# A change to a kernel

A Trainium2 kernel in raw Bass. Each change is traced through the code before it is run; then its result is given, and at the end why.

## The inputs

From the reference program:

~~~python
kernel_name = 'mk_seq_postln_d2_jaxref_r8_1966e7'
~~~

The reference program's inputs, by name, type and shape:

~~~text
L0_attn_x: float32 [16, 256, 128]
L0_attn_wq: float32 [128, 128]
L0_attn_wk: float32 [128, 128]
L0_attn_wv: float32 [128, 128]
L0_attn_wo: float32 [128, 128]
L0_ffn_Wfc_s: float32 [128, 512]
L0_ffn_bfc_s: float32 [512]
L0_ffn_Wproj_s: float32 [512, 128]
L0_ffn_bproj_s: float32 [128]
L0_ffn_Wr: float32 [128, 8]
L0_ffn_Wfc: float32 [8, 128, 512]
L0_ffn_bfc: float32 [8, 512]
L0_ffn_Wproj: float32 [8, 512, 128]
L0_ffn_bproj: float32 [8, 128]
L1_attn_Wq: float32 [128, 1024]
L1_attn_bq: float32 [1024]
L1_attn_Wk: float32 [128, 1024]
L1_attn_bk: float32 [1024]
L1_attn_Wv: float32 [128, 1024]
L1_attn_bv: float32 [1024]
L1_attn_Wo: float32 [1024, 128]
L1_attn_bo: float32 [128]
L1_ffn_ln_gamma: float32 [128]
L1_ffn_ln_beta: float32 [128]
L1_ffn_fc1_q: int32 [128, 512]
L1_ffn_fc1_scales: float32 [1, 512]
L1_ffn_fc1_bias: float32 [512]
L1_ffn_fc2_q: int32 [512, 128]
L1_ffn_fc2_scales: float32 [4, 128]
L1_ffn_fc2_bias: float32 [128]
~~~

## The kernel

This version passes the check below. Parts that the changes do not touch are left out, as marked.

~~~python
from contextlib import ExitStack
import numpy as np
import concourse.bass as bass
from concourse import mybir
F32 = mybir.dt.float32
BF16 = mybir.dt.bfloat16
F16 = mybir.dt.float16
U32 = mybir.dt.uint32
F32R = mybir.dt.float32r
I32 = mybir.dt.int32
ALU = mybir.AluOpType
ACT = mybir.ActivationFunctionType
AX = mybir.AxisListType
P = 128
D = 128
B, S = 16, 256
# ... lines 17 to 34 left out
UNITS = 12
# ... lines 36 to 50 left out
class Batch:
    def __init__(self, quad, rem, of=4, total=B):
        self.quad, self.rem, self.of, self.total = quad, rem, of, total
# ... lines 54 to 56 left out
    def count(self, per, k=0):
        return self.quad * (self.of * per) + (self.rem * per + k)
    def fixed(self):
        return isinstance(self.quad, int)
    def index(self):
        return self.of * self.quad + self.rem if self.fixed() else None
    def valid(self):
        return not self.fixed() or 0 <= self.index() < self.total
# ... lines 65 to 98 left out
def early(b):
    return b.fixed() and b.index() < 2
# ... lines 101 to 115 left out
def build(nc, t):
    ctx = ExitStack()
    with ctx:
# ... lines 119 to 122 left out
        bank = [ctx.enter_context(nc.psum_tensor(f"bank{i}", [P, 512], F32)) for i in range(8)]
# ... lines 124 to 141 left out
        identb = sb("identb", [P, P], BF16)
# ... lines 143 to 221 left out
        beat = sb("beat", [P, UNITS + 1])
        xn = sb("xn", [P, TBK, D])
        with ExitStack() as stage1:
# ... lines 225 to 227 left out
            ET = sb1("ET", [P, UNITS, 512])
            w1 = sb1("w1", [P, EXP, HID])
        with ExitStack() as stage2:
# ... lines 231 to 241 left out
            spare = sb2("spare", [P, 8192 + UNITS * 512 - ARENA2 - 2 * BLK - EXP * HID - 4 * P - HID - ROUTED * TCOLS // 2])
# ... lines 243 to 246 left out
        ET3 = sb("ET3", [P, UNITS, 512])
# ... lines 248 to 254 left out
        probs, ge, wt, sel1, sel2, prb2 = (piece2(NT * NE).rearrange("p (n e) -> p n e", e=NE) for _ in range(6))
        gmax, gsum, grec, top1, top2, wmax, wmax2, tsum, trec = (piece2(NT) for _ in range(9))
        chosen = piece2(NT * NE // 2, BF16)
        cnt = piece2(NE * (NT + 1)).rearrange("p (e n) -> p e n", e=NE)
        before = piece2(NE * (NT + 1)).rearrange("p (e n) -> p e n", e=NE)
        fill, tend, tbase, sbase = (piece2(NE) for _ in range(4))
# ... lines 261 to 288 left out
        xn2, base4, yo = (piece4(2 * BLK).rearrange("p (r t d) -> p r t d", r=2, d=D) for _ in range(3))
# ... lines 290 to 293 left out
        vepsz, rstdz, meanz, offsetz, minus = (pieceW(TBK) for _ in range(5))
# ... lines 295 to 301 left out
        w_in = sem("w_in")
# ... lines 303 to 321 left out
        max_taken = sem("max_taken")
# ... lines 323 to 420 left out
        def _(sp):
            def load_block(now):
                b = now.plus(AHEAD + 2)
                if now.fixed() and now.index() < 0:
                    wait(sp, vp_done, b.index() - 3)
                else:
                    sp.wait_ge(sc_ready, now.count(UNITS, UNITS))
# ... lines 428 to 430 left out
                src = t["xT"][:, at:at + S] if b.fixed() else t["xT"][:, bass.ds(at, S)]
# ... lines 432 to 439 left out
            for dst, name in ((identb, "identb"), (maskb, "maskb"), (identf, "identf")):
                sp.dma_start(dst[:, :], t[name]).then_inc(w_in, 16)
            for lo in (0, 64):
                sp.dma_start(stack[lo + KST:lo + KST + NS, :, 1, :, :].rearrange("p r h t -> p r (h t)"),
                             t["ones"]).then_inc(w_in, 16)
# ... lines 445 to 485 left out
            sp.wait_ge(sc_ready, UNITS * B)
            sp.wait_ge(max_ready, UNITS * B)
# ... lines 488 to 517 left out
        def _(pe):
# ... lines 519 to 522 left out
            def project(b):
                x = xb[:, b.rem, :]
                if b.fixed():
# ... lines 526 to 543 left out
            def max_pair(b, p):
                first = max_bank(b, p)
                if b.fixed() and b.index() == 0 and p == 0:
                    pe.wait_ge(w_in, 80)
                if p == 0:
                    pe.wait_ge(stack_in[b.rem], (b.quad + 1) * 96)
                wait(pe, max_taken, b.count(UNITS, 2 * p - (2 if early(b) else 0)))
# ... lines 551 to 563 left out
                for side in range(2):
                    diag = bank[first + side][:, :].rearrange("p (h k) -> p h k", k=keys)[:, :, keys - P:keys]
                    nc.tensor.matmul(diag, identb[:, :], maskb[:, None, :].to_broadcast([P, len(heads), P]),
                                     start=False, stop=True, skip_group_check=True).then_inc(max_ready, 1)
            def score_pair(b, p):
                if p == 0:
                    pe.wait_ge(max_in[b.rem], (b.quad + 1) * 32)
                    if b.fixed() and b.index() == 0:
                        pe.wait_ge(max_taken, 2 * UNITS)
                wait(pe, exp_done, b.count(UNITS, 2 * p))
# ... lines 574 to 578 left out
                k0 = P if u == 2 else 0
                n_q = S - k0
                for n in range(len(heads)):
                    for side in range(2):
                        rows, hp = head_rows(pair[side][n], KST + NS)
                        last = nc.tensor.matmul(bank[side][:, n * n_q:(n + 1) * n_q],
                                                stack[rows, b.rem, 1, hp, k0:k0 + P], stack[rows, b.rem, 0, hp, k0:S],
                                                start=(n == 0), stop=True, skip_group_check=True)
                        if n == len(heads) - 1:
                            last.then_inc(sc_ready, 1)
            def weigh_values(b, g):
                pe.wait_ge(sel_done, b.count(UNITS, 6 * (g // 2) + 5 + g % 2))
                if g == 0:
                    pe.wait_ge(v_copied, b.count(1, 1))
                if g % 2 == 0:
                    wait(pe, av_copied, b.count(2, g // 2 - 1))
                out = bank[4 + g // 2][:, (g % 2) * S:(g % 2 + 1) * S]
                v = V0[:, b.rem]
                for r in range(HG):
                    h = HG * g + r
                    q = slice(VW * r, VW * (r + 1))
                    nc.tensor.matmul(out[q, :], v[:, 0, h, :], ET[:, 3 * g + r // 2, (r % 2) * S:(r % 2 + 1) * S],
                                     start=(g % 2 == 0), stop=False, skip_group_check=True)
                for r in range(HG):
                    h = HG * g + r
                    q = slice(VW * r, VW * (r + 1))
                    last = nc.tensor.matmul(out[q, P:S], v[:, 1, h, :], ET[:, 3 * g + 2, r * P:(r + 1) * P],
                                            start=False, stop=True, skip_group_check=True)
                last.then_inc(av_ready, 1)
            def transpose_values(b, a):
                pe.wait_ge(av_copied, b.count(2, a + 1))
                if a == 0:
                    pe.wait_ge(rope_read, b.plus(5).count(2, 2) if b.plus(5).valid() else 2 * B)
                else:
                    pe.wait_ge(v_copied, b.plus(4).count(1, 1) if b.plus(4).valid() else B)
                    if not b.plus(2).valid():
                        pe.wait_ge(ln_step, b.count(5, -4))
                for g in range(2):
                    for i in range(TPB):
                        at = (i * 2 + g) * P
                        last = nc.tensor.transpose(bank[7 - a][:, at:at + P],
                                                   av0[:, a, g * S + i * P:g * S + (i + 1) * P], identf[:, :])
                last.then_inc(avT_ready, 1)
            def transpose_max(b):
                pe.wait_ge(nm_step, b.count(4, 4))
                wait(pe, ln_step, b.count(5, -14))
                if b.fixed():
                    wait(pe, v_copied, min(b.index() + 2, B))
                ps = bank[6][:, 0:S // 2].bitcast(BF16)
                for i in range(TPB):
                    last = nc.tensor.transpose(ps[:, i * P:(i + 1) * P],
                                               nmp[:, i].rearrange("p s h -> p (s h)"), identb[:, :])
                last.then_inc(nmt_ready, 1)
            def transpose_att(b):
                pe.wait_ge(att_done, b.count(2, 2))
                wait(pe, xT_copied, b.count(1, 0))
                for i in range(TPB):
                    last = nc.tensor.transpose(bank[7][:, i * P:(i + 1) * P], att0[:, i, :], identf[:, :])
                last.then_inc(attT_ready, 1)
            def out_project(b):
                pe.wait_ge(attT_copied, b.count(1, 1))
                for i in range(TPB):
                    last = nc.tensor.matmul(bank[6][:, i * D:(i + 1) * D], attT0[:, i * P:(i + 1) * P], a0[:, 5, :],
                                            start=True, stop=True)
                last.then_inc(wo_ready, 1)
            def transpose_norm(b):
                pe.wait_ge(xn_done, b.count(1, 1))
                if b.plus(1).valid():
                    pe.wait_ge(att_done, b.count(2, 3))
                else:
                    pe.wait_ge(attT_copied, B)
                for i in range(TPB):
                    last = nc.tensor.transpose(bank[7][:, i * P:(i + 1) * P], xn[:, i, :], identf[:, :])
                last.then_inc(xT_ready, 1)
            def route(first, end):
                if first == 0:
                    pe.wait_ge(wr_in, 48)
                    pe.wait_ge(max_taken, B * UNITS)
                pe.wait_ge(xT_copied, -(-end // TPB))
                for i in range(first, end):
# ... lines 659 to 668 stand in the diff
                        max_pair(nxt2, p)
                    if p == 0:
                        if nxt.valid():
                            transpose_max(nxt)
                        if prev.valid():
                            weigh_values(prev, 2)
                            weigh_values(prev, 3)
                    if p == 1 and n.valid():
                        project(n)
                    if p == 2:
                        if values.valid():
                            project_values(values)
                        if prev.valid():
                            transpose_values(prev, 0)
                    if p == 3 and prev.valid():
                        transpose_values(prev, 1)
                    if p == 4:
                        if prev2.valid():
                            transpose_norm(prev2)
                        if now.valid():
                            weigh_values(now, 0)
                    if p == 5:
                        if prev.valid():
                            transpose_att(prev)
                        if now.valid():
                            weigh_values(now, 1)
                        if prev.valid():
                            out_project(prev)
                    if b.fixed() and b.index() == B - 1:
                        early = NT - 4 * TPB
                        route(early * p // 6, early * (p + 1) // 6)
            pe.wait_ge(a0_in, 16)
            over_heads(pe, step)
            last_b = Batch(0, B - 1).plus(0)
            weigh_values(last_b, 2)
            weigh_values(last_b, 3)
            transpose_values(last_b, 0)
            transpose_norm(Batch(0, B - 2).plus(0))
            transpose_values(last_b, 1)
            route(NT - 4 * TPB, NT - 2 * TPB)
            transpose_att(last_b)
            out_project(last_b)
            route(NT - 2 * TPB, NT - TPB)
            transpose_norm(last_b)
            route(NT - TPB, NT).then_inc(route_ready, 1)
            pe.wait_ge(exp_done, B * UNITS)
            pe.wait_ge(av_copied, 2 * B)
            pe.wait_ge(ln_step, 5 * B)
            def shared_bank(n):
                return bank[(4 if n < FRONT else 6) + n % 2]
            def shared_up(n):
                pe.wait_ge(xp_done, 2 * n + 2)
                if n == 0:
                    pe.wait_ge(w1_fined, 1)
                if n == FRONT:
                    pe.wait_ge(t_gelu, TILES)
                    pe.wait_ge(t_hT, TILES)
                    pe.wait_ge(y_done, TILES)
                halves = xp_tail if n == FRONT + 1 else xp
                for c in range(HC):
                    wait(pe, sgelu_done, n * HC + c - 3)
                    if (n, c) == (0, 2):
                        pe.wait_ge(gate_step, 2)
                    for k, (v, u) in enumerate(PRODUCTS):
                        w = ws_fine[:, c * P:(c + 1) * P] if v else w1_coarse[:, NE, c * P:(c + 1) * P]
                        last = nc.tensor.matmul(bank[c][:, :], w, halves[:, u, :],
                                                start=(k == 0), stop=(k == 2))
                    last.then_inc(sup_ready, 1)
            def shared_down(n):
                pe.wait_ge(sgelu_done, n * HC + HC)
                wait(pe, sacc_done, n - 1)
                if n == 0:
                    pe.wait_ge(brow_in, 32)
                for i in range(TBK):
                    out = shared_bank(n)[:, i * D:(i + 1) * D]
                    nc.tensor.matmul(out, ones_b[:, :], shared_row, start=True, stop=False,
                                     skip_group_check=True)
                    for c in range(HC):
                        last = nc.tensor.matmul(out, hidS[:, n % 2, c, i * P:(i + 1) * P], w2[:, NE, c, :],
                                                start=False, stop=(c == HC - 1), skip_group_check=True)
# ... lines 749 to 825 left out
            def transpose_sum(b):
                pe.wait_ge(c_xn, b.count(1, 1))
                if not b.fixed() or b.index() >= 2:
# ... lines 829 to 833 left out
            def project3(b, j):
# ... lines 835 to 842 left out
                ps = bank[j % 2]
                x = xt3[:, b.rem % 2]
                if j < 8:
                    for k in range(2):
                        for n, (v, u) in enumerate(PRODUCTS):
                            last = nc.tensor.matmul(ps[:, k * S:(k + 1) * S], wqkv[v][:, k, j * P:(j + 1) * P],
                                                    x[:, u, :], start=(n == 0), stop=(n == 2))
                else:
                    if b.fixed() and b.index() == 0 and j == 8:
                        pe.wait_ge(wv_fine, 1)
                    i, half = divmod(j - 8, 2)
                    for n, (v, u) in enumerate(PRODUCTS):
                        last = nc.tensor.matmul(ps[:, :], x[:, u, i * P:(i + 1) * P],
                                                wqkv[v][:, 2, half * 512:(half + 1) * 512], start=(n == 0), stop=(n == 2))
                last.then_inc(p3_ready, 1)
            def scores3(b, i):
                half, _, u, pairs = unit3(2 * i)
                pe.wait_ge(relu_done, b.count(16, 2 * pairs[-1] + 2))
                wait(pe, s3_taken, b.count(UNITS, 2 * i))
# ... lines 862 to 870 left out
            def weigh3(b, g):
                pe.wait_ge(s3_taken, b.count(UNITS, 6 * (g // 2) + 6))
# ... lines 873 to 875 left out
                wait(pe, c_copied, min(b.index() + (3 if g >= 2 else 2), B) if b.fixed() else b.count(1, 3 if g >= 2 else 2))
# ... lines 877 to 909 left out
            def cosformer(b, beside={}):
                nxt, prev = b.plus(1), b.plus(-1)
                for i in range(UNITS // 2):
# ... lines 913 to 988 left out
        def _(dve):
# ... lines 990 to 999 left out
            def pass_on():
                nc.vector.tensor_copy(beat[:, UNITS:UNITS + 1], mhalf[:, 0:1])
# ... lines 1002 to 1007 left out
            def take_max(b, i):
                g, u = paired(i)
                dve.wait_ge(max_ready, b.count(UNITS, i + 1))
# ... lines 1011 to 1016 left out
                nc.vector.tensor_reduce(out, bank[max_bank(b, i // 2) + i % 2][:, :].rearrange("p (h k) -> p h k", k=keys),
                                        axis=AX.X, op=ALU.max, negate=True).then_inc(max_taken, 1)
            def split_max(b):
                dve.wait_ge(max_taken, b.count(UNITS, UNITS))
# ... lines 1021 to 1028 left out
            def normalise(b, a):
# ... lines 1030 to 1036 left out
                nc.vector.tensor_tensor(half, av[:, :, 0:DK0].rearrange("p (t h) d -> p t h d", t=TPB),
                                        rden[:, a].rearrange("p (t h) d -> p t h d", t=TPB)
                                        .to_broadcast([P, TPB, H0 // 2, DK0]), op=ALU.mult).then_inc(att_done, 1)
            def residual(b):
# ... lines 1041 to 1043 left out
                x = X[:, at:at + TPB, :] if b.fixed() else X[:, bass.ds(at, TPB), :]
# ... lines 1045 to 1063 left out
            def step(b):
                nxt2, prev, prev2, n = b.plus(2), b.plus(-1), b.plus(-2), b.plus(AHEAD)
                for p in range(UNITS // 2):
# ... lines 1067 to 1088 left out
            def every(ap):
                return ap.rearrange("p (n o) -> p n o", o=1).to_broadcast([P, NT, NE])
            logits = bank[2][:, 0:NT * NE].rearrange("p (n e) -> p n e", e=NE)
            ranks = rank[:, None, 0:NE].to_broadcast([P, NT, NE])
            dve.wait_ge(sc_ready, UNITS * B)
            dve.wait_ge(max_ready, UNITS * B)
# ... lines 1095 to 1135 left out
            def give_slots():
# ... lines 1137 to 1145 left out
                slotted(nc.vector.tensor_tensor(more, total.to_broadcast([P, NE, NT]),
                                                full[:, None, :].to_broadcast([P, NE, NT]), op=ALU.is_gt))
# ... lines 1148 to 1152 left out
                slotted(nc.vector.tensor_tensor(place, place, sbase[:, None, :].to_broadcast([P, NT, NE]), op=ALU.add))
# ... lines 1154 to 1161 left out
            def give_experts():
                slotted(nc.vector.tensor_tensor(past, iota_t.rearrange("p (t o) -> p t o", o=1).to_broadcast([P, TCOLS, 7]),
                                                tend[:, None, 0:7].to_broadcast([P, TCOLS, 7]), op=ALU.is_ge))
                slotted(nc.vector.tensor_reduce(tabf, past, axis=AX.X, op=ALU.add))
                nc.vector.tensor_copy(tab[:, :], tabf).then_inc(tab_ready, 1)
            def mark(q):
                k0 = q * PER
                n0 = k0 % NT
                def of_tokens(ap, w):
                    return ap[:, None, :].to_broadcast([P, w, PER])
# ... lines 1172 to 1209 left out
            def add_experts(b):
                slot = b.rem % 2
                at = b.count(TPB)
                g = gsel[:, :, at:at + TPB] if b.fixed() else gsel[:, :, bass.ds(at, TPB)]
# ... lines 1214 to 1217 left out
                for i in range(TPB):
                    x = X[:, at + i, :] if b.fixed() else X[:, bass.ds(at + i, 1), :].rearrange("p o d -> p (o d)")
# ... lines 1220 to 1251 left out
            def add_bias3(b, u):
                dve.wait_ge(p3_ready, b.count(UNITS, u + 9))
# ... lines 1254 to 1259 left out
            def weight3(b, j):
                dve.wait_ge(s3_ready, b.count(UNITS, j + 1))
# ... lines 1262 to 1268 left out
                nc.vector.tensor_tensor(ET3[:, j, :].rearrange("p (h q) -> p h q", h=shape[1]),
                                        bank[2 + j % 2][:, :].rearrange("p (h q) -> p h q", h=shape[1]),
                                        tab[:, None, :].to_broadcast(shape), op=ALU.mult).then_inc(s3_taken, 1)
# ... lines 1272 to 1292 left out
            def residual3(b):
                dve.wait_ge(o3_ready, b.count(1, 1))
                at = b.count(TPB)
                x = X[:, at:at + TPB, :] if b.fixed() else X[:, bass.ds(at, TPB), :]
# ... lines 1297 to 1300 left out
                nc.vector.tensor_tensor(yres[:, 0:TPB, :], yres[:, 0:TPB, :],
                                        bo[:, None, :].to_broadcast([P, TPB, D]), op=ALU.add).then_inc(ln3_step, 1)
# ... lines 1303 to 1309 left out
            def apply3(b):
                dve.wait_ge(rstd3_step, b.count(2, 2))
                at = b.count(TPB)
                for i in range(TPB):
                    x = X[:, at + i, :] if b.fixed() else X[:, bass.ds(at + i, 1), :].rearrange("p o d -> p (o d)")
# ... lines 1315 to 1317 left out
            def cosformer(b, beside={}):
                nxt, prev, prev2 = b.plus(1), b.plus(-1), b.plus(-2)
                for j in range(UNITS):
# ... lines 1321 to 1413 left out
        def _(act):
            def load_rows(b):
                at = b.count(TPB)
                src = t["x"].rearrange("(n p) d -> p n d", p=P)
                if b.fixed():
# ... lines 1419 to 1433 left out
            def load_later(b):
                if b.fixed():
                    if b.index() == -1:
                        act.dma_start(b1[:, :, :], t["b1"]).then_inc(w1_in, 16)
                    if b.index() in LATER:
                        load_expert(LATER[b.index()])
# ... lines 1440 to 1443 left out
            def exponentials(b, i):
                g, u = paired(i)
                act.wait_ge(sc_ready, b.count(UNITS, i + 1))
# ... lines 1447 to 1470 left out
            def copy_tokens(b):
                act.wait_ge(xT_ready, b.count(1, 1))
                at = b.count(S)
                x = XT[:, at:at + S] if b.fixed() else XT[:, bass.ds(at, S)]
# ... lines 1475 to 1479 left out
            def step(b):
                nxt, prev, prev2 = b.plus(1), b.plus(-1), b.plus(-2)
                values, n = b.plus(AHEAD - 1), b.plus(AHEAD)
                for i in range(UNITS):
# ... lines 1484 to 1510 left out
            act.wait_ge(max_ready, UNITS * B)
# ... lines 1512 to 1543 left out
            def copy_sum(b):
                act.wait_ge(c_xT, b.count(1, 1))
                at = b.count(S)
                x = XT[:, at:at + S] if b.fixed() else XT[:, bass.ds(at, S)]
                nc.scalar.activation(x, bank[4][:, 0:S], ACT.Copy).then_inc(c_copied, 1)
            def cosformer(b, beside={}):
# ... lines 1550 to 1554 left out
                for j in range(UNITS):
                    if j in beside:
                        beside[j]()
                    if j < 8 and nxt.valid():
                        act.wait_ge(p3_ready, nxt.count(UNITS, j + 1))
                        if j == 0:
                            wait(act, s3_ready, nxt.count(UNITS, -UNITS))
# ... lines 1562 to 1602 left out
            act.wait_ge(s3_ready, UNITS * B)
# ... lines 1604 to 1615 left out
        def _(pool):
# ... lines 1617 to 1626 left out
            def select(b, i):
                g, u = paired(i)
                pool.wait_ge(exp_done, b.count(UNITS, i + 1))
# ... lines 1630 to 1640 left out
            def keep(b):
                pool.wait_ge(xn_done, b.count(1, 1))
                at = b.count(TPB)
                x = X[:, at:at + TPB, :] if b.fixed() else X[:, bass.ds(at, TPB), :]
# ... lines 1645 to 1655 left out
            def step(b):
                prev2, n = b.plus(-2), b.plus(AHEAD)
                if b.fixed() and b.index() == B - 5:
                    split_bias()
                for i in range(UNITS):
# ... lines 1661 to 1692 left out
            pool.wait_ge(sc_ready, UNITS * B)
            pool.wait_ge(max_ready, UNITS * B)
# ... lines 1695 to 1734 left out
            def fetch_experts(b):
                slot = b.rem % 2
                at = b.count(TPB)
                mine = slotu[:, :, at:at + TPB] if b.fixed() else slotu[:, :, bass.ds(at, TPB)]
                wait(pool, c_step, b.count(9, -12) if not b.fixed() or b.index() >= 2 else 0)
# ... lines 1740 to 1752 left out
            def keep_sum(b):
                pool.wait_ge(c_xn, b.count(1, 1))
                at = b.count(TPB)
                x = X[:, at:at + TPB, :] if b.fixed() else X[:, bass.ds(at, TPB), :]
                nc.gpsimd.tensor_copy(x, xn[:, 0:TPB, :]).then_inc(c_kept, 1)
            def cosformer(b):
                nxt2, prev = b.plus(2), b.plus(-1)
                if nxt2.valid():
                    fetch_experts(nxt2)
                    finish_sum(nxt2)
                    wait(pool, p3_ready, nxt2.count(UNITS, -UNITS))
# ... lines 1764 to 1766 left out
                    x = XT[:, at:at + S] if nxt2.fixed() else XT[:, bass.ds(at, S)]
# ... lines 1768 to 1778 left out
            def twice(n):
# ... lines 1780 to 1783 left out
                nc.gpsimd.tensor_tensor(base4[:, n % 2], base4[:, n % 2], half_bias[:, None, :].to_broadcast([P, TBK, D]),
# ... lines 1785 to 1798 left out
            nc.gpsimd.tensor_tensor(half_bias, fb2[:, :], mhalf[:, 0:1].to_broadcast([P, D]), op=ALU.mult).then_inc(bias_step, 1)
# ... lines 1800 to 1820 left out
def constants():
# ... lines 1822 to 1846 left out
    return {"rope": rope, "identf": np.eye(P, dtype=np.float32), "identb": np.eye(P).astype(bf16), "maskb": mask,
# ... lines 1848 to 1879 left out
~~~

## The check

Each version is built for the chip and then run in the instruction-level simulator with its race detector on. The run must end, and the outputs must be finite and agree with the reference within bounds. A version can fail by a data race, a semaphore race, a deadlock, NaN or inf, wrong values, a read of memory that it has not written, or a refusal by the build. The simulator fills memory that was never written with NaN and refuses most reads of bytes that still belong to an earlier tile. The race detector takes semaphore waits and drains, with what follows from them, as order. Queue order serves between TensorE's matmuls and transposes, except in the row-tile case below; on another engine it does not order a compute instruction's write after an earlier compute instruction's read, whatever the distance. It also counts as data races, when nothing orders them, two engines on one PSUM bank and 32-partition quadrant, reads included; two matmuls from different row tiles of one tiling mode into one bank and quadrant; and two Pool instructions in which different Q7 cores both read or both write the same 16 partitions, the cores being counted from each operand's start partition. A wait on an engine's compute instruction covers its earlier compute instructions. Most reads of SBUF or PSUM bytes last written under another tensor's name are refused, padding included.

## Change 1, to the kernel above

~~~diff
--- before.py
+++ after.py
@@ -659,10 +659,20 @@
                     last = nc.tensor.matmul(bank[2][:, i * NE:(i + 1) * NE], XT[:, i * P:(i + 1) * P], wr[:, :],
                                             start=True, stop=True)
                 return last
+            def keep_on(ps, count):
+                unit = identb[:, None, :].to_broadcast([P, 4, P])
+                for _ in range(count):
+                    nc.tensor.matmul(ps[:, :].rearrange("p (r n) -> p r n", r=4), identb[:, :], unit, start=True, stop=True)
             def step(b):
                 now, nxt, nxt2, prev, prev2 = b, b.plus(1), b.plus(2), b.plus(-1), b.plus(-2)
                 values, n = b.plus(AHEAD - 1), b.plus(AHEAD)
+                if b.fixed() and b.index() in (-2, -1):
+                    keep_on(bank[5], 36 if b.index() == -2 else 8)
+                if b.fixed() and b.index() == B - 2:
+                    pe.wait_ge(max_taken, B * UNITS)
                 for p in range(UNITS // 2):
+                    if b.fixed() and b.index() >= B - 2:
+                        keep_on(bank[3], 2)
                     if now.valid():
                         score_pair(now, p)
                     if nxt2.valid():
~~~

### Trace

1. The hunks in order.
 - A helper `keep_on(ps, count)` is added. It issues `count` TensorE matmuls with stationary `identb[:, :]` and moving `identb` broadcast to [P, 4, P], writing all 512 columns of one bank.
 - `step` at index -2 or -1 calls it first: 36 or 8 matmuls into `bank[5]`.
 - `step` at index B - 2 = 14 gains `pe.wait_ge(max_taken, B * UNITS)`, value 192.
 - Each of the six `p` passes at index 14 and up starts with two matmuls into `bank[3]`.
 - No increment, allocation or tag is added.

2. Operand legality. `identb` is `sb("identb", [P, P], BF16)`, so the stationary operand is 128x128. The moving operand is 4 x 128 = 512 columns, and the output is 512 fp32 = 2048 bytes, exactly one bank. The Trainium skill's PSUM page sets that as the limit. The broadcast steps 0 in a later dim only, so partitions still come from dim 0. Legal.

3. Is bank 5 free at steps -2 and -1? `out = bank[4 + g // 2]` puts `weigh_values` g = 2, 3 there, guarded by `prev.valid()`, so first in step 1. Transposes use `bank[7 - a]` and `bank[6]`. The body of `max_bank` is left out. However, early blocks may run one pair ahead (`2 * p - 2`), and `score_pair(0, 0)` waits `max_taken >= 2 * UNITS` before writing banks 0 and 1, so the second early pair fits banks 0 and 1. On that reading nothing else touches bank 5 then. The later `start=(g % 2 == 0)` clears the written bits left set, so no residue is added.

4. Bank 3 at steps 14 and 15. Can DVE still read it through `take_max`? PE issues `max_pair(nxt2, p)`; the last valid one is block 15 in step 13. There are 16 * 12 = 192 `max_ready` increments, and each reduce gives one `max_taken`. The new wait at 192 therefore covers every max read before the first bank 3 write. `route` writes `bank[2]`, and step 15 follows step 14 on the same queue. Closed by the added wait.

5. Can that wait hang? At that point PE has issued all of step 13, including every `max_pair`. DVE needs those 192 units and whatever PE issued up to step 13. No printed line makes block 15's reduce need a PE product of step 14. The previous code waits for the same value at `route(0, ...)` in step 15. DVE's step lines 1067 to 1088 are left out; nothing printed makes a cycle.

6. Later users of bank 3: `shared_up` writes `bank[c]`, also on TensorE, with `start=(k == 0)`. `weight3` reads `bank[2 + j % 2]` much later, after `s3_ready`. Queue order and those waits cover it.

7. Who writes `identb`, and does PE know when? SP issues `sp.dma_start(dst[:, :], t[name]).then_inc(w_in, 16)` for `identb`, `maskb`, `identf` (48), then two `ones` transfers (80). The printed PE wait is `if b.fixed() and b.index() == 0 and p == 0: pe.wait_ge(w_in, 80)`, inside `max_pair`.

8. Trace step -2: `nxt2` is block 0. The first statement after the names is `keep_on(bank[5], 36)`, which reads `identb` twice per matmul. Only then comes the `p` loop, and in it `max_pair(0, 0)` with its wait for 80. So 36 matmuls precede the wait.

9. Could an earlier step carry the wait? `transpose_values(prev)` waits on block `b.plus(5)` after `project(n)`, which gives `AHEAD` = 4, so steps -4 and -3 plausibly run `project(0)`, `project(1)` and `project_values(0)`. `transpose_max` and `weigh_values` are not valid there. Before `over_heads` PE waits only `a0_in >= 16`, a different semaphore. The projection bodies, lines 526 to 543, are left out. The printed line puts the `w_in` wait at the first printed `identb` matmul, where it would be needless had PE already taken it.

10. Does another wait imply it? The Trainium skill's DMA page says completions are not ordered between DMAs even of one issuer, and only a semaphore's full increment shows that data landed. `a0_in` or an x load of block 0 or 1, which SP issues ahead of `identb`, says nothing of it. A chain through DVE would need DVE to have learned, by its own wait or through another engine, that the `identb` load is complete, and no printed line shows that.

11. Form of the failure: the small `identb` load may land in time in the simulator, because two projection steps precede, so a read of unwritten bytes is only possible. The missing order between the DMA write and the PE read exists on every schedule. `bank[5]` contents are discarded, so values would not suffer.

12. Ranking: the unordered `identb` read at step -2 comes first, with an unwritten read as its timing-dependent variant. Bank 3 and the added wait hold on the printed lines. The forecast is a data race between the `identb` load and `keep_on`, with the left-out projection lines as the remaining doubt.

Verdict before the run: it fails with a data race (chance of passing: 27 in 100).

### Result

The version failed with a data race.

~~~text
RaceCondition: Single-core race (core 0)
READ(identb) without proper synchronization with prior op WRITE(identb) that updates w_in to 16, but this READ only waited on w_in >= 0. The prior op is SDMA packets on HWDGE queue of SP (qSPDynamicHW) engines 0,1,2,3,4,5,6,7,8,9,10,11,12,13,14,15 (#7 on engine 0).
Prior Instruction I-59 :  SP DMACopy out=[dt.bfloat16@identb_set:[[128, 128], [1, 128]]] in=[dt.bfloat16@in_identb_set:[[128, 128], [1, 128]]] queue=qSPDynamicHW mode=Copy oob_is_err=True cce_op=AluOpType.bypass single_packet=False ant_dge_precooked=True  update:S[w_in]+=16
Current Instruction I-552 :  PE Matmult out=[dt.float32@bank5_set:[[512, 128], [1, 512]]] in=[dt.bfloat16@identb_set:[[128, 128], [0, 4], [1, 128]], dt.bfloat16@identb_set:[[128, 128], [1, 128]]] start_tensor_calc=True stop_tensor_calc=True tile_size=(128, 128) tile_position=(0, 0) 
~~~

## Trying a fix

Steps 7 and 8 found it: I-59 loads `identb` (`w_in` to 16), and PE's I-552, a `keep_on` matmul into `bank5`, had waited only for `w_in` >= 0. A wait for 80 must precede `keep_on`; 16 could mix completions of several transfers.

~~~diff
--- before.py
+++ after.py
@@ -668,4 +668,5 @@
                 values, n = b.plus(AHEAD - 1), b.plus(AHEAD)
                 if b.fixed() and b.index() in (-2, -1):
+                    pe.wait_ge(w_in, 80)
                     keep_on(bank[5], 36 if b.index() == -2 else 8)
                 if b.fixed() and b.index() == B - 2:
~~~

The wait stands before the first `identb` read and uses the value that `max_pair(0, 0)` already waits for in the same step, with no valid PE work between, so it should add no deadlock. No increment or byte changes. The remaining risk is a fault that the first one hid: a use of bank 5 in left-out lines, or the wait for 192 at step 14. The printed lines speak against both. Chance of passing: 83 in 100.

The patched version passed the check.

The pass confirms that the wait for 80 orders the `identb` load before the fillers of steps -2 and -1; the patched version was not run on a chip. The patch cures the fault and keeps every filler matmul. It gives up only that the 36 fillers could start before all five `w_in` transfers have landed. The wait in `max_pair` is now redundant but harmless. No run tested the `bank[3]` hunk or the wait for 192 alone.

## Why change 1 failed

The Trainium skill's DMA page gives the rule that decides the case: a transfer's data has landed only once the full semaphore increment has arrived, so the reading engine needs a wait for a count that proves the whole load landed, directly or through another engine. Before the change, the wait inside `max_pair` for block 0 stood ahead of the printed matmuls that read `identb`.

On a chip the reads could meet bytes not yet landed. The product goes to `bank[5]`, and the later value groups there open with `start=(g % 2 == 0)`, so the stale result is likely discarded and outputs likely unharmed (not run).

The trace in hindsight. The forecast was right. Steps 7 and 8 decided it, and both hold. Step 7's sums hold: 3 transfers give 48, 5 give 80. Step 4's 16 * 12 = 192 holds.

Steps 3, 5, 9 and 10 leaned on left-out lines: `max_bank`, DVE's step, and the projection bodies with the value 4 for `AHEAD`. The message settles the doubt of steps 9 and 10: PE took no earlier `w_in` wait, and nothing ordered the pair by another route. The patched version keeps the `bank[5]` and `bank[3]` matmuls and the wait for 192, so its pass supports steps 3, 4 and 5 in the simulator.

To carry over. When an instruction is placed ahead of a kernel's first use of a loaded constant, check that a wait for a count that proves the whole load landed comes before it, on the reading engine or through another engine, even where the result is thrown away. Where several transfers in flight share the semaphore, as here, that count must cover them all.
